# A change to a kernel

A Trainium2 kernel in raw Bass. Each change is traced through the code before it is run; then its result is given, and at the end why.

## The inputs

From the reference program:

~~~python
kernel_name = 'mk_adaln_ffn_d4_seqx_r4_2518c5'
~~~

The reference program's inputs, by name, type and shape:

~~~text
x: float32 [4, 512, 512]
fside_BxSxS_0: float32 [4, 512, 512]
cond_512: float32 [4, 128]
L0_cond_w: float32 [512]
L0_cond_u: float32 [512]
L0_ffn_w1: float32 [2048, 512]
L0_ffn_b1: float32 [2048]
L0_ffn_ln_g: float32 [2048]
L0_ffn_ln_b: float32 [2048]
L0_ffn_w2: float32 [512, 2048]
L0_ffn_b2: float32 [512]
L1_cond_w: float32 [512]
L1_cond_u: float32 [512]
L1_ffn_w_up: float32 [1024, 512]
L1_ffn_w_down: float32 [512, 1024]
L2_cond_w: float32 [512]
L2_cond_u: float32 [512]
L2_ffn_W_gate: float32 [8, 512]
L2_ffn_w_gate_proj: float32 [8, 512, 256]
L2_ffn_w_up_proj: float32 [8, 512, 256]
L2_ffn_w_down_proj: float32 [8, 256, 512]
L3_cond_w: float32 [512]
L3_cond_u: float32 [512]
L3_ffn_SU_ug: float32 [512]
L3_ffn_SU_dp: float32 [2048]
L3_ffn_Wscale_ug: float32 [4096]
L3_ffn_Wscale_dp: float32 [512]
L3_ffn_W_up: float32 [2048, 512]
L3_ffn_W_gate: float32 [2048, 512]
L3_ffn_W_down: float32 [512, 2048]
~~~

## The kernel

This version passes the check below. Parts that the changes do not touch are left out, as marked.

~~~python
from contextlib import ExitStack
import concourse.bass as bass
from concourse import mybir
F32 = mybir.dt.float32
F32R = mybir.dt.float32r
BF16 = mybir.dt.bfloat16
F16 = mybir.dt.float16
U32 = mybir.dt.uint32
ALU = mybir.AluOpType
ACT = mybir.ActivationFunctionType
AXIS = mybir.AxisListType
ds = bass.ds
P = 128
LAYERS = 4
BATCH, TIME, CH = 4, 512, 512
TOK = BATCH * TIME
CT = CH // P
TILES = TOK // P
TPB = TIME // P
UNITS = CT * BATCH
FF0, FF1, FF3 = 2048, 1024, 2048
# ... lines 22 to 33 left out
ROUTE_COLS = sum(width for _, width in ROUTE_CONSTANTS)
EPS = 1e-5
# ... lines 36 to 46 left out
    def at(self, i):
        return self.sem, self.start + (i + 1) * self.step
def due(j, lag, n, every=1):
    i, left = divmod(j - lag, every)
    return range(i, i + 1) if left == 0 and 0 <= i < n else ()
# ... lines 52 to 79 left out
class Tables:
# ... lines 81 to 105 left out
    def set_constants(self, eng):
# ... lines 107 to 111 left out
        eng.memset(c["minus_half"][:, :], -0.5)
# ... lines 113 to 170 left out
class Ternary:
# ... lines 172 to 179 left out
    def round(self, eng, i):
        raw, inv = self.raw[i % self.slots], self.c["wscale_inv"]
# ... lines 182 to 188 left out
    def __init__(self, core, scope, c, d, out, layer, slots, gate=None, preloads=(), banks=(),
                 first=0, count=UNITS, tiles=None, added=()):
        self.preloads, self.layer, self.c, self.banks = preloads, layer, c, banks
        self.core, self.slots, self.gate, self.count = core, slots, gate, count
# ... lines 193 to 206 left out
    def E(self, name):
        return self.e.setdefault(name, self.core.event(self.tag + name))
# ... lines 209 to 393 left out
        eng.activation(r0, fd, ACT.Ln, bias=self.c["tiny"][:, :]).then_inc(*self.E("ln").inc)
# ... lines 395 to 400 left out
        eng.activation(r0, r0, ACT.Exp, scale=-1.0).then_inc(*self.E("recip").inc)
# ... lines 402 to 427 left out
def front(core, c, d, z_out, down_mid):
# ... lines 429 to 431 left out
    E = lambda n: e.setdefault(n, core.event(f"front_{n}"))
# ... lines 433 to 436 left out
    with ExitStack() as s:
# ... lines 438 to 442 left out
        junk = core.sb(s, "front_junk", [P, CT * FF0 // 4], BF16)
        pieces = [d["w12"][:, 1, k:k + PIECE] for k in range(0, CT * FF0, PIECE)]
        pieces += [d["wud"][:, t, k:k + PIECE] for t in range(2) for k in range(0, CT * FF1, PIECE)]
        N1, N2, NU = CT, CT * FF0 // PIECE, CT * FF1 // PIECE
# ... lines 447 to 453 left out
        half = CT * FF0 // 4
# ... lines 455 to 488 left out
        def _(eng):
            def total(n):
# ... lines 491 to 494 left out
                else:
                    eng.wait_ge(*E("scales").at(0))
# ... lines 497 to 540 left out
        def _(eng):
# ... lines 542 to 550 left out
            def scale(n):
                eng.wait_ge(*E("total").at(n))
                for at, size in ((((0, 1), P * CT * FF0),), (((1, 2), P * CT * FF0), ((2, 4), P * CT * FF1)))[n]:
                    at = slice(*at)
                    last = eng.tensor_scalar(c["wscales"][:, at], p_sum[:, at], 1.0 / size, EPS, ALU.mult, ALU.max)
                last.then_inc(*E("scales").inc)
                eng.wait_ge(*E("scales").at(n))
                at = slice(0, 1) if n == 0 else slice(1, 4)
                eng.reciprocal(c["wscale_inv"][:, at], c["wscales"][:, at]).then_inc(*E("inverse").inc)
# ... lines 560 to 585 left out
def layer0(core, c, d, z_in, wkv_out, tern):
    nc = core.nc
    e = {}
    def E(name):
        return e.setdefault(name, core.event(f"l0_{name}"))
    FT = FF0 // P
# ... lines 592 to 594 left out
    with ExitStack() as s:
# ... lines 596 to 599 left out
        a, n, qt2 = pair("a", FF0), pair("n", FF0), pair("qt2_", FF0, BF16)
        ident16, ident16_ready = core.sb(s, "l0_ident16", [P, P], F16), E("ident16")
        y = pair("y", CH)
        diag = [core.sb(s, "l0_diag", [P, P], F32)] * 2
        junk = core.sb(s, "l0_junk", [P, CH], BF16)
        ss1, m1, rr1, mr1, iv1, c1, dq1 = (col(x) for x in ("ss1", "m1", "rr1", "mr1", "iv1", "c1", "dq1"))
        rdq1 = col("rdq1")
        mean, ss2, rstd, ss3, m3 = (col(x) for x in ("mean", "ss2", "rstd", "ss3", "m3"))
        rr3, mr3, iv3, c3, dq3 = (col(x) for x in ("rr3", "mr3", "iv3", "c3", "dq3"))
        rows = {k: core.sb(s, f"l0_row_{k}", [P, w], F32) for k, w in (("b1", FF0), ("g", FF0), ("b", FF0), ("b2", CH))}
        p_z = p_t = core.banks(s, "l0_pz", [P, CH])
        p_a = core.banks(s, "l0_pa", [P, FF0])
# ... lines 612 to 643 left out
        def _(eng):
# ... lines 645 to 653 left out
                eng.wait_ge(*E("qm1").at(i))
                for k in range(CT):
                    last = eng.matmul(p_t[:, k * P:(k + 1) * P], low_half(qm1[p], k), ident16[:, :], start=True, stop=True)
                last.then_inc(*E("cols_of_q1").inc)
            def bias(i, p):
                if i == 0:
                    eng.wait_ge(*bias_in.at(0))
                eng.wait_ge(*E("diag").at(i))
                if i >= 1:
                    eng.wait_ge(*E("silu").at(i - 1))
                if i >= 3:
                    eng.wait_ge(*E("qt2").at(i - 3))
                for m in range(FF0 // 512):
                    eng.matmul(p_a[:, m * 512:(m + 1) * 512], diag[p][:, :], rows["b1"][:, m * 512:(m + 1) * 512],
                               start=True, stop=False)
            def up(i, p):
                eng.wait_ge(*E("qt1").at(i))
                for m in range(FF0 // 512):
                    for k in range(CT):
                        last = eng.matmul(p_a[:, m * 512:(m + 1) * 512], qt1[p][:, k * P:(k + 1) * P],
                                          w1[:, k * FF0 + m * 512:k * FF0 + (m + 1) * 512],
                                          start=False, stop=(k == CT - 1))
                last.then_inc(*E("up").inc)
            def cols_of_q2(i, p):
                eng.wait_ge(*E("qm2").at(i))
                eng.wait_ge(*E("silu").at(up_to_last(i + 2)))
                for k in range(FT):
                    last = eng.matmul(p_a[:, k * P:(k + 1) * P], low_half(n[p], k), ident16[:, :], start=True, stop=True)
                last.then_inc(*E("cols_of_q2").inc)
            def down(i, p):
                eng.wait_ge(*E("qt2").at(i))
                if i >= 1:
                    eng.wait_ge(*E("x").at(i - 1))
                eng.wait_ge(*tern.signed.at(W2_PARTS - 1))
                for k in range(FT):
                    last = eng.matmul(p_y[:, :], qt2[p][:, k * P:(k + 1) * P], w2[:, k * CH:(k + 1) * CH],
                                      start=(k == 0), stop=(k == FT - 1))
                last.then_inc(*E("down").inc)
            def cols_of_y(i, p):
                eng.wait_ge(*E("y").at(i))
                for k in range(CT):
                    last = eng.transpose(p_x[:, k * P:(k + 1) * P], y[p][:, k * P:(k + 1) * P], c["ident"][:, :])
                last.then_inc(*E("cols_of_y").inc)
            for j in range(TILES + 4):
                for i in due(j, 1, TILES):
                    w.den_on_tensor(eng, i, i % w.slots)
                for i in due(j, 1, TILES):
                    bias(i, i % 2)
                for i in due(j, 0, TILES):
                    rows_of_z(i, i % 2)
                for i in due(j, 1, TILES):
                    up(i, i % 2)
                for i in due(j, 4, TILES):
                    down(i, i % 2)
                for i in due(j, 1, TILES):
                    w.num_on_tensor(eng, i, i % w.slots)
                for i in due(j, 3, TILES):
                    cols_of_q2(i, i % 2)
                for i in due(j, 4, TILES):
                    cols_of_y(i, i % 2)
                for i in due(j, 0, TILES):
                    cols_of_q1(i, i % 2)
        @block.scalar
        def _(eng):
            def squares1(i, p):
                eng.wait_ge(*E("rows_of_z").at(i))
                if i >= 1:
                    eng.wait_ge(*E("ss1").at(i - 1))
                if i >= 2:
                    eng.wait_ge(*E("rr1_v").at(i - 2))
                eng.activation(junk[:, :], p_z[:, :], ACT.Square, accum_out=ss1[p][:, :]).then_inc(*E("ss1").inc)
            def q1_cols(i, p):
                eng.wait_ge(*E("cols_of_q1").at(i))
                if i >= 2:
                    eng.wait_ge(*E("up").at(i - 2))
                eng.activation(qt1[p][:, :], p_t[:, :], ACT.Identity, bias=c["neg_of_half"][:, :]).then_inc(*E("qt1").inc)
            def diagonal(i, p):
                eng.wait_ge(*E("rdq1").at(i))
                if i >= 1:
                    eng.wait_ge(*E("up").at(i - 1))
                eng.activation(diag[p][:, :], c["ident"][:, :], ACT.Identity, scale=rdq1[p][:, :]).then_inc(*E("diag").inc)
            def silu(i, p):
                eng.wait_ge(*E("up").at(i))
                if i >= 2:
                    eng.wait_ge(*E("t").at(i - 2))
                    eng.wait_ge(*E("ss3").at(i - 2))
                eng.activation(a[p][:, :], p_a[:, :], ACT.Silu, scale=dq1[p][:, :]).then_inc(*E("silu").inc)
            def gelu(i, p):
                eng.wait_ge(*E("silu").at(i))
                if i >= 2:
                    eng.wait_ge(*E("mean").at(i - 2))
                eng.activation(a[p][:, :], a[p][:, :], ACT.Gelu, accum_out=mean[p][:, :]).then_inc(*E("gelu").inc)
            def squares2(i, p):
                eng.wait_ge(*E("mean").at(i))
                if i >= 2:
                    eng.wait_ge(*E("rstd_v").at(i - 2))
                    eng.wait_ge(*E("cols_of_q2").at(i - 2))
                eng.activation(n[p][:, :], a[p][:, :], ACT.Square, bias=mean[p][:, :], accum_out=ss2[p][:, :]).then_inc(*E("ss2").inc)
            def squares3(i, p):
                eng.wait_ge(*E("n").at(i))
                if i >= 2:
                    eng.wait_ge(*E("rr3_v").at(i - 2))
                eng.activation(a[p][:, :], n[p][:, :], ACT.Square, accum_out=ss3[p][:, :]).then_inc(*E("ss3").inc)
            def q2_cols(i, p):
                eng.wait_ge(*E("cols_of_q2").at(i))
                if i >= 2:
                    eng.wait_ge(*E("down").at(i - 2))
                eng.activation(qt2[p][:, :], p_a[:, :], ACT.Identity, bias=c["neg_of_half"][:, :]).then_inc(*E("qt2").inc)
            eng.preload_act_table_set(EXP_LN_TABLES)
            for j in range(TILES + 3):
                for i in due(j, 1, TILES):
                    w.recip_ln(eng, i, i % w.slots)
                for i in due(j, 3, TILES):
                    squares3(i, i % 2)
                for i in due(j, 0, TILES):
                    squares1(i, i % 2)
                for i in due(j, 0, TILES):
                    w.exps(eng, i, i % w.slots)
                for i in due(j, 1, TILES):
                    w.recip_exp(eng, i, i % w.slots)
                for i in due(j, 1, TILES):
                    silu(i, i % 2)
                for i in due(j, 1, TILES):
                    gelu(i, i % 2)
                for i in due(j, 0, TILES):
                    diagonal(i, i % 2)
                for i in due(j, 1, TILES):
                    w.take_num(eng, i, i % w.slots)
                for i in due(j, 3, TILES):
                    q2_cols(i, i % 2)
                for i in due(j, 1, TILES):
                    squares2(i, i % 2)
                for i in due(j, 0, TILES):
                    q1_cols(i, i % 2)
                for k in (2 * j, 2 * j + 1):
                    if k < len(tern.parts):
# ... lines 790 to 857 stand in the diff
                    eng.wait_ge(*rows_in.at(2))
                if i >= 2:
                    eng.wait_ge(*E("cols_of_q2").at(i - 2))
                eng.scalar_tensor_tensor(n[p][:, :], a[p][:, :], mean[p][:, :], rows["g"][:, :], ALU.add, ALU.mult).then_inc(*E("t").inc)
                eng.wait_ge(*E("t").at(i))
                eng.scalar_tensor_tensor(n[p][:, :], n[p][:, :], rstd[p][:, :], rows["b"][:, :], ALU.mult, ALU.add).then_inc(*E("n").inc)
            def max3(i, p):
                eng.wait_ge(*E("n").at(i))
# ... lines 866 to 881 stand in the diff
            def residual(i, p):
                eng.wait_ge(*E("cols_of_y").at(i))
                eng.tensor_tensor(x_tile(i), x_tile(i), t3(p_x[:, :]), ALU.add).then_inc(*E("x").inc)
            eng.tensor_copy(ident16[:, :], c["ident"][:, :]).then_inc(*ident16_ready.inc)
            for j in range(TILES + 4):
                for i in due(j, 0, TILES):
# ... lines 888 to 899 stand in the diff
                    scales3(i, i % 2)
                for i in due(j, 0, TILES):
                    scales1(i, i % 2)
                for i in due(j, 3, TILES):
# ... lines 904 to 918 stand in the diff
                for i in due(j, 1, TILES):
# ... lines 920 to 927 stand in the diff
def layer1(core, c, d, ratio, wkv_out, down_mid, down_full, load_up):
    nc = core.nc
    e = {}
    def E(name):
        return e.setdefault(name, core.event(f"l1_{name}"))
    OT = FF1 // P
    r_in = core.dma_event("l1_ratio_loaded")
    with ExitStack() as s:
        pair = lambda n, w, dt=F32: core.pair(s, f"l1_{n}_", [P, w], dt)
        col = lambda n: core.pair(s, f"l1_{n}_", [P, 1], F32)
        rt, gate = pair("rt", CH), pair("gate", CH)
        z = gate
        qm1, qt1 = pair("qm1_", CH), pair("qt1_", CH, BF16)
        h, sums, hh, hl = pair("h", FF1), pair("sums", FF1), pair("hh", FF1, F32R), pair("hl", FF1, F32R)
        ident16, ident16_ready = core.sb(s, "l1_ident16", [P, P], F16), E("ident16")
        qm2, qt2, y = pair("qm2_", FF1), pair("qt2_", FF1, BF16), pair("y", CH)
        m1, c1, dq1, ds1 = (col(x) for x in ("m1", "c1", "dq1", "ds1"))
        m2, iv2, c2, dq2 = (col(x) for x in ("m2", "iv2", "c2", "dq2"))
        p_z = p_t = core.banks(s, "l1_pz", [P, CH])
        p_u = core.banks(s, "l1_pu", [P, FF1])
        p_g = core.banks(s, "l1_pg", [P, FF1])
        p_y = p_x = core.banks(s, "l1_py", [P, CH])
        p_h = core.banks(s, "l1_ph", [P, CH])
        x_tile = lambda i: c["x"][:, :, ds(i * P, P)]
        t3 = lambda ap: ap.rearrange("p (k t) -> p k t", t=P)
        H = core.sb(s, "H_layer1", [P, 1, CT, CT, P], F32R)
        hadamard_row = lambda k: H[:, 0, k, :, :].rearrange("p b q -> p (b q)")
        H_built, H_last = core.event("l1_hadamard"), 6
        wu, wd = c["wut"], c["wdt"]
        H16, h16_in = core.sb(s, "H16", [P, P], F32), core.event("h16_loaded", 16)
        every16 = lambda t: t.rearrange("(m s) n -> m (s n)", s=FF3 // P)
        dt = WholeTransform(core, s, lambda i: every16(down_mid)[:, ds(i * CH, CH)],
                            lambda i: every16(down_full)[:, ds(i * CH, CH)], H16, p_h, "down_second")
        w = Wkv(core, s, c, d, wkv_out, 2, 2, preloads=("recip",), added=("both", "later", "num"),
                banks=[core.banks(s, "l1_wkv", [P, TIME])])
        block = s.enter_context(nc.Block())
        @block.sync
        def _(eng):
            eng.dma_start(H16[:, :], d["had_tiles"]).then_inc(*h16_in.inc)
            def load(i, p):
                if i >= 2:
                    eng.wait_ge(*E("z").at(i - 2))
                eng.dma_start(t3(rt[p][:, :]), ratio.rearrange("p (k t) -> p k t", k=CT)[:, :, ds(i * P, P)]).then_inc(*r_in[p].inc)
            for j in range(TILES + 4):
                for i in due(j, 0, TILES):
                    load(i, i % 2)
                for i in due(j, 0, TILES):
                    w.load_exps(eng, i, i % w.slots)
                for i in due(j, 1, TILES):
                    w.load_values(eng, i, i % w.slots)
                for i in due(j, 3, TILES):
                    w.store(eng, i, i % w.slots)
                for i in due(j, 2, TILES):
                    dt.load(eng, i, i % 2)
                for i in due(j, 4, TILES):
                    dt.store(eng, i, i % 2)
                for m in due(j, 2, UP_AHEAD):
                    load_up(eng, m)
            w.stored(eng)
            dt.all_stored(eng)
        @block.tensor
        def _(eng):
            def hadamard_z(i, p):
                eng.wait_ge(*H_built.at(H_last))
                eng.wait_ge(*E("z").at(i))
                if i >= 1:
                    eng.wait_ge(*E("qt1").at(i - 1))
                for k in range(CT):
                    last = eng.matmul(p_z[:, :], z[p][:, k * P:(k + 1) * P], hadamard_row(k).bitcast(F32),
                                      start=k == 0, stop=k == CT - 1)
                last.then_inc(*E("rows_of_z").inc)
            def cols_of_q1(i, p):
                eng.wait_ge(*ident16_ready.at(0))
                eng.wait_ge(*E("qm1").at(i))
                for k in range(CT):
                    last = eng.matmul(p_t[:, k * P:(k + 1) * P], low_half(qm1[p], k), ident16[:, :], start=True, stop=True)
                last.then_inc(*E("cols_of_q1").inc)
            def up(i, p):
                eng.wait_ge(*E("qt1").at(i))
                if i >= 1:
# ... lines 1008 to 1071 left out
        def _(eng):
            def round1(i, p):
                eng.wait_ge(*E("c1").at(i))
                if i >= 2:
                    eng.wait_ge(*E("cols_of_q1").at(i - 2))
                eng.activation(qm1[p][:, :], p_z[:, :], ACT.Identity, bias=c["pos_round16"][:, :],
                                    scale=c1[p][:, :]).then_inc(*E("qm1").inc)
# ... lines 1079 to 1157 left out
        def _(eng):
# ... lines 1159 to 1175 left out
            def scales(i, p, m, iv, cc, dq, unit, wscale, tag):
                eng.wait_ge(*E("m" + tag).at(i))
                eng.tensor_scalar(m[p][:, :], m[p][:, :], unit, EPS, ALU.mult, ALU.max).then_inc(*E("mk" + tag).inc)
                eng.wait_ge(*E("mk" + tag).at(i))
                eng.reciprocal(iv[p][:, :], m[p][:, :]).then_inc(*E("iv" + tag).inc)
                if i >= 2:
                    eng.wait_ge(*E("dq_used" + tag).at(i - 2))
                eng.tensor_scalar(dq[p][:, :], m[p][:, :], wscale, 1.0 / 127.0, ALU.mult, ALU.mult).then_inc(*E("dq" + tag).inc)
                eng.wait_ge(*E("iv" + tag).at(i))
                if i >= 2:
                    eng.wait_ge(*E("qm" + tag).at(i - 2))
                eng.tensor_scalar(cc[p][:, :], iv[p][:, :], unit, 127.0, ALU.mult, ALU.mult).then_inc(*E("c" + tag).inc)
            e["dq_used2"] = E("y")
            def max1(i, p):
                eng.wait_ge(*E("rows_of_z").at(i))
                if i >= 2:
                    eng.wait_ge(*E("dq1").at(i - 2))
                eng.tensor_reduce(m1[p][:, :], p_z[:, :], AXIS.X, ALU.max, apply_absolute_value=True).then_inc(*E("m1").inc)
            def scales1(i, p):
                eng.wait_ge(*E("m1").at(i))
                eng.tensor_scalar(m1[p][:, :], m1[p][:, :], 1.0 / 127.0, EPS * CH ** 0.5 / 127.0, ALU.mult, ALU.max).then_inc(*E("mk1").inc)
# ... lines 1197 to 1199 left out
                eng.reciprocal(c1[p][:, :], m1[p][:, :]).then_inc(*E("c1").inc)
                if i >= 2:
                    eng.wait_ge(*E("ds1").at(i - 2))
                eng.tensor_scalar(dq1[p][:, :], m1[p][:, :], c["wscales"][:, 2:3], CH ** -0.5, ALU.mult, ALU.mult).then_inc(*E("dq1").inc)
                eng.wait_ge(*E("dq1").at(i))
                if i >= 2:
                    eng.wait_ge(*E("c2").at(i - 2))
                eng.tensor_scalar(ds1[p][:, :], dq1[p][:, :], dq1[p][:, :], FF1 ** -0.5, ALU.mult, ALU.mult).then_inc(*E("ds1").inc)
# ... lines 1208 to 1217 left out
            def scales2(i, p):
                eng.wait_ge(*E("ds1").at(i))
                scales(i, p, m2, iv2, c2, dq2, ds1[p][:, :], c["wscales"][:, 3:4], "2")
# ... lines 1221 to 1264 left out
class LayerStart:
    def __init__(self, core, scope, d, up_front):
# ... lines 1267 to 1274 left out
        self.diag = [[sb(f"in3_diag{k}_{t}", [P, P]) for t in range(TPB)] for k in range(2)]
# ... lines 1276 to 1285 left out
class LayerInput:
    def __init__(self, core, scope, c, d, ratio, banks, spare, start):
        self.core, self.c, self.d, self.ratio = core, c, d, ratio
# ... lines 1289 to 1294 left out
        self.minus_H, self.su, self.diag = start.minus_H, start.su_ug, start.diag
# ... lines 1296 to 1299 left out
    def E(self, name):
        return self.e.setdefault(name, self.core.event(f"in3_{name}"))
# ... lines 1302 to 1319 left out
    def diagonals(self, eng, i):
        if i >= 1:
            eng.wait_ge(*self.E("cols_of_y").at(CT * (i - 1) + CT - 1))
        for t in range(TPB):
            for k in range(2):
                weight = self.c["moe_weight"][:, i * TPB + t, k:k + 1]
                last = eng.tensor_scalar(self.diag[k][t][:, :], self.c["ident"][:, :], weight, None, ALU.mult)
        last.then_inc(*self.E("diag").inc)
    def cols_of_y(self, eng, i):
        eng.wait_ge(*self.E("diag").at(i))
        for t in range(TPB):
            eng.wait_ge(*self.gathered[i % 2 * TPB + t].at(i // 2 * 2 + 1))
            for o in range(CT):
                for k in range(2):
                    last = eng.matmul(self.banks[:, o, t * P:(t + 1) * P], self.parts[i % 2][k][t][:, o * P:(o + 1) * P],
                                      self.diag[k][t][:, :], start=k == 0, stop=k == 1)
# ... lines 1336 to 1402 left out
def experts(core, c, d, ratio, ratio3, up_front, up_in, block, start):
    nc = core.nc
    e = {}
    def E(name, step=1):
        return e.setdefault(name, core.event(f"moe_{name}", step))
# ... lines 1408 to 1418 left out
    with ExitStack() as s:
# ... lines 1420 to 1424 left out
        columns_of, at = {}, 0
        for name, width in ROUTE_CONSTANTS:
            columns_of[name], at = consts[:, at:at + width], at + width
        before, number, index, lane = (columns_of[n] for n in ("before", "number", "index", "lane"))
# ... lines 1429 to 1544 left out
        def _(eng):
# ... lines 1546 to 1600 left out
            def gate_up(j):
# ... lines 1602 to 1605 left out
                if j >= 2:
                    eng.wait_ge(*E("silu").at(j - 2))
# ... lines 1608 to 1690 left out
        def _(eng):
# ... lines 1692 to 1718 left out
            def silu(j):
# ... lines 1720 to 1722 left out
                eng.activation(sg[j % HS][:, :], p_gu[j % 2][:, 0:EXP_H], ACT.Silu).then_inc(*E("silu").inc)
# ... lines 1724 to 1743 left out
            for j in range(TURNS + 2):
# ... lines 1745 to 1754 left out
                for n in block_of(j, 1, 0):
                    silu(n)
# ... lines 1757 to 1768 left out
                for n in block_of(j, 1, 1):
                    silu(n)
# ... lines 1771 to 1776 left out
                for n in block_of(j, 1, 2):
                    silu(n)
                for n in block_of(j, 1, 3):
                    silu(n)
# ... lines 1781 to 1788 left out
                for n in block_of(j, 1, 4):
                    silu(n)
# ... lines 1791 to 1833 left out
        def _(eng):
# ... lines 1835 to 1913 left out
            def hidden(j):
                eng.wait_ge(*E("silu").at(j))
# ... lines 1916 to 2008 left out
def gated_ffn(core, c, d, ratio, block, before, start):
    nc = core.nc
    e = {}
    def E(name, step=1):
        return e.setdefault(name, core.event(f"ffn3_{name}", step))
# ... lines 2014 to 2016 left out
    with ExitStack() as s:
# ... lines 2018 to 2060 left out
        def _(eng):
# ... lines 2062 to 2071 left out
            def silu(i, slot, t):
# ... lines 2073 to 2079 left out
                eng.activation(hf[t], p_g[t][:, :], ACT.Silu, scale=scale).then_inc(*E(f"silu{t}").inc)
# ... lines 2081 to 2089 left out
            silu(0, 0, 0)
            high_h(0, 0, 0)
            inp.gate_and_round(eng, 1)
            silu(0, 0, 1)
            high_h(0, 0, 1)
            inp.round_transformed(eng, 1)
            silu(1, 1, 0)
            high_h(1, 1, 0)
            inp.gate_and_round(eng, 2)
            silu(1, 1, 1)
            high_h(1, 1, 1)
            inp.round_transformed(eng, 2)
            silu(2, 2, 0)
            high_h(2, 2, 0)
            inp.gate_and_round(eng, 3)
            silu(2, 2, 1)
# ... lines 2106 to 2108 left out
            for i in range(3, N):
                for t in range(HT):
                    silu(i, i % U, t)
# ... lines 2112 to 2138 left out
        def _(eng):
            def product(i, slot, which, t):
                tok = slice(slot % BATCH * TIME, (slot % BATCH + 1) * TIME)
                ps, free, done = (p_g[t], f"silu{t}", f"gate{t}") if which == "gate" else (p_u[t], f"h{t}", f"up{t}")
# ... lines 2143 to 2208 left out
        def _(eng):
# ... lines 2210 to 2215 left out
            def hidden(i, slot, t):
                eng.wait_ge(*E(f"up{t}").at(i))
                eng.wait_ge(*E(f"silu{t}").at(i))
# ... lines 2219 to 2243 left out
            eng.tensor_scalar(up_s[:, :, 0:HT], up_s[:, :, 0:HT], CH ** -0.5, None, ALU.mult).then_inc(*E("scales").inc)
            eng.wait_ge(*E("scales").at(0))
# ... lines 2246 to 2273 left out
def build(nc, d, out):
    ctx = ExitStack()
    with ctx:
        core = Core(nc, ctx)
# ... lines 2278 to 2284 left out
        c = {
# ... lines 2286 to 2288 left out
            "wscales": sb("wscales", [P, 4]), "wscale_inv": sb("wscale_inv", [P, 4]),
# ... lines 2290 to 2295 left out
        for k, n in enumerate(("neg_round", "pos_round", "minus_half", "tiny", "minus_tiny", "neg_of_half", "pos_round16")):
# ... lines 2297 to 2307 left out
        with ExitStack() as s:
            front(core, c, d, of_layer(0), down_mid)
            PART = 1024
            parts = [(d["w12"][:, 1, k:k + PART], c["w2t"][:, k:k + PART], 1) for k in range(0, CT * FF0, PART)]
# ... lines 2312 to 2332 left out
    I = {k: np.asarray(v) for k, v in inputs.items()}
# ... lines 2334 to 2384 left out
~~~

## The check

Each version is built for the chip and then run in the instruction-level simulator with its race detector on. The run must end, and the outputs must be finite and agree with the reference within bounds. A version can fail by a data race, a semaphore race, a deadlock, NaN or inf, wrong values, a read of memory that it has not written, or a refusal by the build. The simulator fills memory that was never written with NaN and refuses most reads of bytes that still belong to an earlier tile. The race detector takes semaphore waits and drains, with what follows from them, as order. Queue order serves between TensorE's matmuls and transposes, except in the row-tile case below; on another engine it does not order a compute instruction's write after an earlier compute instruction's read, whatever the distance. It also counts as data races, when nothing orders them, two engines on one PSUM bank and 32-partition quadrant, reads included; two matmuls from different row tiles of one tiling mode into one bank and quadrant; and two Pool instructions in which different Q7 cores both read or both write the same 16 partitions, the cores being counted from each operand's start partition. A wait on an engine's compute instruction covers its earlier compute instructions. Most reads of SBUF or PSUM bytes last written under another tensor's name are refused, padding included.

## Change 1, to the kernel above

~~~diff
--- before.py
+++ after.py
@@ -790,68 +790,86 @@
                         tern.sign(eng, k)
         @block.gpsimd
         def _(eng):
-            def rsqrt(out, p, i, name):
+            def root(out, ss, width, i, p, name, last_use):
+                eng.wait_ge(*E("ss" + name[-1]).at(i))
+                if i >= 2:
+                    eng.wait_ge(*E(last_use).at(i - 2))
+                eng.tensor_scalar(out[p][:, :], ss[p][:, :], width * EPS, None, ALU.add).then_inc(*E(name + "_v").inc)
                 eng.wait_ge(*E(name + "_v").at(i))
                 eng.tensor_tensor(out[p][:, :], out[p][:, :], c["minus_half"][:, :], ALU.pow).then_inc(*E(name).inc)
             def rsqrt1(i, p):
-                rsqrt(rr1, p, i, "rr1")
-            def rsqrt2(i, p):
-                rsqrt(rstd, p, i, "rstd")
+                root(rr1, ss1, CH, i, p, "rr1", "c1")
             def rsqrt3(i, p):
-                rsqrt(rr3, p, i, "rr3")
+                root(rr3, ss3, FF0, i, p, "rr3", "c3")
+            def deviation(i, p):
+                eng.wait_ge(*E("ss2").at(i))
+                if i >= 2:
+                    eng.wait_ge(*E("n").at(i - 2))
+                eng.tensor_scalar(rstd[p][:, :], ss2[p][:, :], 1.0 / FF0, EPS, ALU.mult, ALU.add).then_inc(*E("rstd_v").inc)
+                eng.wait_ge(*E("rstd_v").at(i))
+                eng.tensor_tensor(rstd[p][:, :], rstd[p][:, :], c["minus_half"][:, :], ALU.pow).then_inc(*E("rstd").inc)
+            def negative_mean(i, p):
+                eng.wait_ge(*E("gelu").at(i))
+                eng.tensor_scalar(mean[p][:, :], mean[p][:, :], -1.0 / FF0, None, ALU.mult).then_inc(*E("mean").inc)
+            def unscale(dq, mr, width, wscale, i, p, tag, last_use):
+                eng.wait_ge(*E("mr" + tag).at(i))
+                if i >= 2:
+                    eng.wait_ge(*E(last_use).at(i - 2))
+                eng.tensor_scalar(dq[p][:, :], mr[p][:, :], wscale, width ** 0.5 / 127.0, ALU.mult, ALU.mult).then_inc(*E("dq" + tag).inc)
+            def unscale1(i, p):
+                unscale(dq1, mr1, CH, c["wscales"][:, 0:1], i, p, "1", "silu")
+            def unscale3(i, p):
+                unscale(dq3, mr3, FF0, c["wscales"][:, 1:2], i, p, "3", "y")
+            def inverse1(i, p):
+                eng.wait_ge(*E("iv1").at(i))
+                if i >= 2:
+                    eng.wait_ge(*E("diag").at(i - 2))
+                eng.tensor_scalar(rdq1[p][:, :], iv1[p][:, :], c["wscale_inv"][:, 0:1], 127.0 * CH ** -0.5,
+                                  ALU.mult, ALU.mult).then_inc(*E("rdq1").inc)
             for j in range(TILES + 3):
                 for i in due(j, 3, TILES):
                     rsqrt3(i, i % 2)
                 for i in due(j, 0, TILES):
                     rsqrt1(i, i % 2)
-                for i in due(j, 2, TILES):
-                    rsqrt2(i, i % 2)
                 for i in due(j, 0, TILES):
                     w.products(eng, i, i % w.slots)
+                for i in due(j, 3, TILES):
+                    unscale3(i, i % 2)
+                for i in due(j, 0, TILES):
+                    inverse1(i, i % 2)
+                for i in due(j, 0, TILES):
+                    unscale1(i, i % 2)
+                for i in due(j, 1, TILES):
+                    negative_mean(i, i % 2)
+                for i in due(j, 1, TILES):
+                    deviation(i, i % 2)
         @block.vector
         def _(eng):
-            def mean_square(out, ss, width, i, p, ready, name, last_use):
-                eng.wait_ge(*E(ready).at(i))
-                if i >= 2:
-                    eng.wait_ge(*E(last_use).at(i - 2))
-                eng.tensor_scalar(out[p][:, :], ss[p][:, :], 1.0 / width, EPS, ALU.mult, ALU.add).then_inc(*E(name + "_v").inc)
-            def scales(i, p, m, rr, mr, iv, cc, dq, wscale, tag):
+            def scales(i, p, m, rr, mr, iv, cc, width, tag):
                 eng.wait_ge(*E("rr" + tag).at(i))
                 eng.wait_ge(*E("m" + tag).at(i))
-                eng.tensor_scalar(mr[p][:, :], m[p][:, :], rr[p][:, :], EPS, ALU.mult, ALU.max).then_inc(*E("mr" + tag).inc)
+                if i >= 2:
+                    eng.wait_ge(*E("dq" + tag).at(i - 2))
+                eng.tensor_scalar(mr[p][:, :], m[p][:, :], rr[p][:, :], EPS * width ** -0.5, ALU.mult, ALU.max).then_inc(*E("mr" + tag).inc)
                 eng.wait_ge(*E("mr" + tag).at(i))
+                if tag == "1" and i >= 2:
+                    eng.wait_ge(*E("rdq1").at(i - 2))
                 eng.reciprocal(iv[p][:, :], mr[p][:, :]).then_inc(*E("iv" + tag).inc)
-                if i >= 2:
-                    eng.wait_ge(*E("dq_used" + tag).at(i - 2))
-                eng.tensor_scalar(dq[p][:, :], mr[p][:, :], wscale, 1.0 / 127.0, ALU.mult, ALU.mult).then_inc(*E("dq" + tag).inc)
                 eng.wait_ge(*E("iv" + tag).at(i))
                 eng.tensor_scalar(cc[p][:, :], iv[p][:, :], rr[p][:, :], 127.0, ALU.mult, ALU.mult).then_inc(*E("c" + tag).inc)
-            e["dq_used1"], e["dq_used3"] = E("silu"), E("y")
             def max1(i, p):
                 eng.wait_ge(*E("rows_of_z").at(i))
                 if i >= 2:
                     eng.wait_ge(*E("mr1").at(i - 2))
                 eng.wait_ge(*E("ss1").at(i))
                 eng.tensor_reduce(m1[p][:, :], p_z[:, :], AXIS.X, ALU.max, apply_absolute_value=True).then_inc(*E("m1").inc)
-            def mean_square1(i, p):
-                mean_square(rr1, ss1, CH, i, p, "ss1", "rr1", "c1")
             def scales1(i, p):
-                scales(i, p, m1, rr1, mr1, iv1, c1, dq1, c["wscales"][:, 0:1], "1")
+                scales(i, p, m1, rr1, mr1, iv1, c1, CH, "1")
             def quant1(i, p):
                 eng.wait_ge(*E("c1").at(i))
                 if i >= 2:
                     eng.wait_ge(*E("cols_of_q1").at(i - 2))
                 eng.tensor_scalar(qm1[p][:, :], p_z[:, :], c1[p][:, :], ROUND16, ALU.mult, ALU.add).then_inc(*E("qm1").inc)
-            def inverse1(i, p):
-                eng.wait_ge(*E("dq1").at(i))
-                if i >= 2:
-                    eng.wait_ge(*E("diag").at(i - 2))
-                eng.reciprocal(rdq1[p][:, :], dq1[p][:, :]).then_inc(*E("rdq1").inc)
-            def negative_mean(i, p):
-                eng.wait_ge(*E("gelu").at(i))
-                eng.tensor_scalar(mean[p][:, :], mean[p][:, :], -1.0 / FF0, None, ALU.mult).then_inc(*E("mean").inc)
-            def deviation(i, p):
-                mean_square(rstd, ss2, FF0, i, p, "ss2", "rstd", "n")
             def centred(i, p):
                 eng.wait_ge(*E("rstd").at(i))
                 if i == 0:
@@ -866,16 +884,15 @@
                 if i >= 2:
                     eng.wait_ge(*E("mr3").at(i - 2))
                 eng.tensor_reduce(m3[p][:, :], n[p][:, :], AXIS.X, ALU.max, apply_absolute_value=True).then_inc(*E("m3").inc)
-            def mean_square3(i, p):
-                mean_square(rr3, ss3, FF0, i, p, "ss3", "rr3", "c3")
             def scales3(i, p):
-                scales(i, p, m3, rr3, mr3, iv3, c3, dq3, c["wscales"][:, 1:2], "3")
+                scales(i, p, m3, rr3, mr3, iv3, c3, FF0, "3")
             def quant2(i, p):
                 eng.wait_ge(*E("c3").at(i))
                 eng.wait_ge(*E("ss3").at(i))
                 eng.tensor_scalar(n[p][:, :], n[p][:, :], c3[p][:, :], ROUND16, ALU.mult, ALU.add).then_inc(*E("qm2").inc)
             def y_out(i, p):
                 eng.wait_ge(*E("down").at(i))
+                eng.wait_ge(*E("dq3").at(i))
                 if i >= 2:
                     eng.wait_ge(*E("cols_of_y").at(i - 2))
                 eng.scalar_tensor_tensor(y[p][:, :], p_y[:, :], dq3[p][:, :], rows["b2"][:, :], ALU.mult, ALU.add).then_inc(*E("y").inc)
@@ -888,12 +905,8 @@
                     w.cap(eng, i, i % w.slots)
                 for i in due(j, 1, TILES):
                     w.scan_n(eng, i, i % w.slots)
-                for i in due(j, 3, TILES):
-                    mean_square3(i, i % 2)
                 for i in due(j, 0, TILES):
                     w.scan_d(eng, i, i % w.slots)
-                for i in due(j, 0, TILES):
-                    mean_square1(i, i % 2)
                 for i in due(j, 0, TILES):
                     max1(i, i % 2)
                 for i in due(j, 3, TILES):
@@ -904,15 +917,11 @@
                     quant2(i, i % 2)
                 for i in due(j, 0, TILES):
                     quant1(i, i % 2)
-                for i in due(j, 0, TILES):
-                    inverse1(i, i % 2)
                 for i in due(j, 4, TILES):
                     y_out(i, i % 2)
                 for i in due(j, 2, TILES):
                     centred(i, i % 2)
                 for i in due(j, 1, TILES):
-                    negative_mean(i, i % 2)
-                for i in due(j, 1, TILES):
                     w.newton(eng, i, i % w.slots)
                 for i in due(j, 4, TILES):
                     residual(i, i % 2)
@@ -920,8 +929,6 @@
                     w.quotient(eng, i, i % w.slots)
                 for i in due(j, 2, TILES):
                     max3(i, i % 2)
-                for i in due(j, 1, TILES):
-                    deviation(i, i % 2)
                 for k in (2 * j, 2 * j + 1):
                     if k < len(tern.parts):
                         tern.round(eng, k)
~~~

### Trace

1. The diff, in order:
 - gpsimd: `rsqrt` becomes `root`, which adds the `_v` step (reads ss1/ss3, writes rr1/rr3, increments `rr1_v`/`rr3_v`).
 - gpsimd: `deviation` (ss2, rstd) and `negative_mean` (mean) arrive from vector.
 - gpsimd: `unscale1`/`unscale3` write dq1/dq3 from mr1/mr3 and wscales. `inverse1` writes rdq1 from iv1 and wscale_inv.
 - gpsimd loop: rsqrt3, rsqrt1, products, unscale3, inverse1, unscale1, negative_mean, deviation.
 - vector: `scales` loses the dq write, gains waits on dq(i-2) and, for tag 1, rdq1(i-2), and changes the floor to `EPS * width ** -0.5`.
 - vector: `mean_square*`, `inverse1`, `negative_mean` and `deviation` go. `y_out` gains a wait on dq3(i).
 - The scalar and tensor sections are not touched. All buffers that the moved steps write are [P,1] SBUF pairs; no PSUM bank changes.

2. Arithmetic. Let W be the width. `root` gives (ss + W·EPS)^-0.5, which is the old rr times W^-0.5. Then mr = max(m·rr, EPS·W^-0.5) is the old mr times W^-0.5, and iv is the old iv times W^0.5. The product `iv * rr * 127` is the old c. `unscale` multiplies by wscale and W^0.5/127, giving the old dq. `inverse1` multiplies iv1 by wscale_inv and 127·CH^-0.5, giving 127/(mr_old·wscale), the old reciprocal of dq1. Values agree up to rounding.

3. Is `wscale_inv[:, 0:1]` the inverse of `wscales[:, 0:1]`, and is it written? In front, with n = 0, `at = slice(0, 1)` and `eng.reciprocal(c["wscale_inv"][:, at], c["wscales"][:, at])` writes it. The constants are in c under the same names. Whether the end of front's block orders vector's writes before Pool's reads rests on unprinted lines. Scalar already reads `c["ident"]` in layer 0's `diagonal` without a local wait. No fault is shown here.

4. rr1 reuse, i = 2, slot 0. `root` waits `ss1` at 2 and `c1` at 0. The c1(0) instruction is the last reader of rr1[0], and the mr1(0) read stands before it on vector. The pow waits `rr1_v` at 2. For ss1, `squares1(2)` waits `rr1_v` at 0, now incremented by the Pool instruction that reads ss1[0]. The name[-1] index yields "1" and "3". rr3 is the same with c3. Closed.

5. mean and rstd. `negative_mean(i)` waits gelu(i). The earlier readers of mean[p] are squares2(i-2) and centred(i-2). `silu(i)` waits `t` at i-2, and t(i-2) follows rstd(i-2), hence ss2(i-2), so both readers are finished before gelu(i). `squares2(i)` waits mean(i) and, before overwriting ss2, `rstd_v` at i-2. `deviation(i)` waits `n` at i-2, the last reader of rstd[p]. `centred` waits rstd(i). Closed.

6. mr and iv. At i = 2, writing mr1[0] requires dq1(0), so Pool's read in unscale1(0) is over. Vector's own read in iv1(0) was waited for by the c1(0) step. Writing iv1[0] requires rdq1(0); the c1(0) read of iv1[0] was waited for in quant1(0). For tag 3 iv3 has no Pool reader, and quant2 waits c3. Closed.

7. rdq1 and dq3. `inverse1(i)` waits `iv1` at i and `diag` at i-2; `diagonal(i)` waits `rdq1` at i. `unscale3(i)` waits mr3(i) and y(i-2), and `y_out` has the new `eng.wait_ge(*E("dq3").at(i))`. Both directions are covered.

8. dq1, reverse direction: `unscale1(i)` waits `silu` at i-2, so the old reader is done. Forward direction: what orders `silu(i)`, which reads `scale=dq1[p][:, :]`, after unscale1(i)'s write? Its own waits are `up` at i, `t` at i-2 and `ss3` at i-2. None is dq1.

9. Before the change the order came through a chain: dq1(i) → `inverse1` waits `dq1` → rdq1 → diag → bias matmul → up → silu. Now `inverse1` waits only `iv1`, so dq1 has dropped out of that chain. Could Pool's position still cover it? A wait on rdq1(i) covers Pool instructions earlier than inverse1(i). The loop runs `inverse1(i, i % 2)` first and `unscale1(i, i % 2)` after, so unscale1(i) is not covered.

10. Tile 0 by hand.
 - Pool, j = 0: rsqrt1(0), products(0), inverse1(0) raising rdq1 to 1, unscale1(0) writing dq1[0].
 - Scalar, j = 0: diagonal(0) after rdq1 reaches 1; q1_cols(0) after cols_of_q1(0), which hangs on qm1(0), c1(0), iv1(0), mr1(0), rr1(0).
 - Tensor, j = 1: bias(0) on diag(0), then up(0) on qt1(0).
 - Scalar, j = 1: silu(0) on up(0).
 All Pool events in this chain are rr1(0) and rdq1(0), both earlier than unscale1(0).

11. Could another wait met earlier help? It would have to be on dq1(0) or on a later Pool instruction. The printed waits on `dq1` are in `scales`, first at i = 2, vector's trip j = 2. The following Pool work begins with rsqrt1(1) and products(1) at j = 1. rr1(1) feeds scales1(1), quant1(1) and cols_of_q1(1), which tensor issues at the end of j = 1, after up(0); rr1_v(1) is first waited for in squares1(3). inverse1(1) and unscale1(1) come next; rdq1(1) is first waited for on scalar in diagonal(1), after silu(0). negative_mean(0) waits gelu(0), later than silu(0). The Wkv bodies are left out; den_on_tensor(0), recip_ln(0) and recip_exp(0) belong to tile 0, and products(0) also stands before unscale1(0). exps(1) supplies products(1) and cannot wait on it. No printed path gives the order.

12. Middle trip i = 7: silu(7) waits up(7), t(5), ss3(5). dq1(5) is implied by mr1(7), but dq1(7) is not. Last tile i = 15: up(15) brings rdq1(15), not dq1(15). The gap is in every tile. In time the short Pool operation likely finishes long before sixteen up matmuls, so the number read would likely be right, but no semaphore establishes it.

13. Deadlock. Pool at trip j waits rows of scalar and vector from trip j or before: ss3(j-3), iv1(j), gelu(j-1), ss2(j-1), n(j-3). Scalar's diagonal(j) comes after gelu(j-1) and needs rdq1(j), which Pool issues before negative_mean(j-1). squares2(j-1) needs mean(j-1), and Pool reaches it without needing ss2 first. Vector's y_out(j-4) needs dq3(j-4) from Pool trip j-1; centred(j-2) needs rstd(j-2) from the same trip. No cycle appears. Pool's lag-3 work ends at j = 18, inside `TILES + 3`.

14. Legality. The new Pool operands are all SBUF [P,1] tiles; the Trainium skill's "PSUM — Partial Sum Buffer" forbids Pool only PSUM operands, and none is passed. All new operands span the same 128 partitions, so each Q7 core keeps to its own 16.

15. Forecast: values, reuse and progress hold. The deciding fault is the write of dq1[p] by Pool's unscale1(i) against scalar's read in silu(i), unordered from tile 0 because rdq1 no longer follows dq1 and silu waits only for up. A race detector that takes only semaphore order should report it as a data race on SBUF.

Verdict before the run: it fails with a data race (chance of passing: 5 in 100).

### Result

The version failed with a data race.

~~~text
RaceCondition: Single-core race (core 0)
READ(l0_dq1_0) without proper synchronization with prior op WRITE(l0_dq1_0) which is Pool instruction #10, but this READ is only synchronized with Pool instructions through #9.
Prior Instruction I-3704 :  PL TensorScalarPtr wait:S[wkv0_0_loaded1]>=65 out=[dt.float32@l0_dq1_0_set:[[1, 128], [1, 1]]] in=[dt.float32@l0_mr1_0_set:[[1, 128], [1, 1]], dt.float32@wscales_set:[[4, 128], [1, 1]], 0.17816863777928757] op0=AluOpType.mult reverse0=False op1=AluOpType.mult reverse1=False apply_transpose=False is_tensor_scalar_addr=False is_scalar_tensor_tensor=False is_tensor_tensor_scan=False negate_second_output=False  update:S[wkv0_0_loaded0]++1
Current Instruction I-3083 : ACT Activation wait:S[tern1_loaded2]>=17 out=[dt.float32@l0_a_0_set:[[2048, 128], [1, 2048]]] in=[dt.float32@l0_pa_set:[[2048, 128], [1, 2048]], 0, dt.float32@l0_dq1_0_set:[[1, 128], [1, 1]], 0] func=ActivationFunctionType.Silu  update:S[down_first_out]++1
~~~

## Trying a fix

Steps 8 to 11 found this fault. The READ of `l0_dq1_0` is I-3083, `silu`; the WRITE, I-3704 or Pool #10, is `unscale1`, one past the ordered #9. `silu` needs its own wait on `dq1` at i, independent of Pool order.

~~~diff
--- before.py
+++ after.py
@@ -738,4 +738,5 @@
                     eng.wait_ge(*E("t").at(i - 2))
                     eng.wait_ge(*E("ss3").at(i - 2))
+                eng.wait_ge(*E("dq1").at(i))
                 eng.activation(a[p][:, :], p_a[:, :], ACT.Silu, scale=dq1[p][:, :]).then_inc(*E("silu").inc)
             def gelu(i, p):
~~~

`dq1` counts one increment per tile, so its wait at i orders each `silu(i)` after `unscale1(i)`. Pool issues that write in trip i, before scalar's trip i + 1; its reverse wait names only `silu(i - 2)`, so no cycle arises. The other moved `[P, 1]` operands have waits both ways in the printed lines. What remains is a second fault hidden by the first, in the Wkv bodies or at the block boundary. Chance of passing: 90 in 100.

The patched version passed the check.

The pass confirms the patch for the simulator; the patched version was not run on a chip. It cures the fault and keeps the whole change. From tile 1 on the wait repeats order that was already there. "`silu` needs its own wait" is too strong: issuing `unscale1` before `inverse1` would let the rdq1 wait cover the write (not run). The second fault feared in left-out lines did not show.

## Why change 1 failed

A wait on another engine's compute instruction covers that one and that engine's earlier compute instructions, never a later one; this is the check's rule. Before the change, `inverse1` read dq1, and its wait carried the order to `silu`. The Trainium skill's "Trainium Architecture — The Big Picture" calls unsynced concurrent access a real hazard, so a chip could read the scale before it is written (not run).

The trace in hindsight. The forecast was right. Steps 8 to 10 decided it. Step 11 has one false phrase, "rr1_v(1) is first waited for in squares1(3)": Pool's own `root(1)` waits for it first, with `eng.wait_ge(*E(name + "_v").at(i))`; squares1(3) is the first on scalar, and the conclusion stands. Steps 3 and 11 rested on left-out lines, the end of front's block and the Wkv bodies. The message settles the doubt in step 11, since nothing there ordered this read. The pass of the patched version settles, for the simulator, the doubt in step 3 and the progress argument of step 13. Step 12 is false where it says that dq1(7) is not implied, that up(15) leaves dq1(15) open and that the gap is in every tile, and so is "from tile 0" in step 15 if it means the later tiles too. From tile 1 on, scalar runs `squares2(i - 1)` before `silu(i)`, and its wait for mean(i - 1) is on Pool's `negative_mean(i - 1)`, which stands after `unscale1(i)` in Pool's trip i, so it covers the dq1(i) write. Only tile 0, which has no such earlier `squares2`, is open, and the message names that tile's slot. Step 12's timing is a guess.

To carry over. When a small operation moves to another engine and a successor stops reading its result, list every reader that has no wait of its own on that result, and check that each still has a wait reaching the moved write, counting which instructions of the new queue come before the awaited one.
